# A change to a kernel

A Trainium2 kernel in Tile for eight cores. Each change is traced through the code before it is run; then its result is given, and at the end why.

## The inputs

From the reference program:

~~~python
kernel_name = 'mk_decoder_preln_d1_seqx_r4_babcd8'
~~~

The reference program's inputs, by name, type and shape, before any split over the cores:

~~~text
x: bfloat16 [2, 1024, 256]
ctx_768: bfloat16 [2, 77, 192]
L0_attn_Wq: bfloat16 [256, 256]
L0_attn_Wk: bfloat16 [256, 256]
L0_attn_Wv: bfloat16 [256, 256]
L0_attn_Wo: bfloat16 [256, 256]
L0_attn_pek: bfloat16 [513, 16]
L0_attn_pev: bfloat16 [513, 16]
L0_xattn_Wq: bfloat16 [256, 1024]
L0_xattn_Wk: bfloat16 [192, 1024]
L0_xattn_Wv: bfloat16 [192, 1024]
L0_xattn_Wo: bfloat16 [1024, 256]
L0_xattn_bo: bfloat16 [256]
L0_ffn_wg: bfloat16 [256, 8]
L0_ffn_W: bfloat16 [8, 256, 256]
L0_ffn_b: bfloat16 [8, 256]
~~~

## The kernel

This version passes the check below. Parts that the changes do not touch are left out, as marked.

~~~python
import contextlib
import concourse.bass as bass
import concourse.tile as tile
from concourse import mybir
from concourse.bass import AP
BF = mybir.dt.bfloat16
F32 = mybir.dt.float32
U32 = mybir.dt.uint32
ALU = mybir.AluOpType
ACTF = mybir.ActivationFunctionType
AX = mybir.AxisListType
NEG = -1.0e30
def input_shard_spec():
    return {
        "x": ("core_a", None, None),
        "ctx_768": ("core_a", None, None),
    }
def sap(t, off, dims):
    return AP(t.tensor, t.offset + off, [list(t.ap[0])] + [list(d) for d in dims])
def raw(t):
    return t.tensor if hasattr(t, "tensor") else t
def kernel(tc, ins, outs):
# ... lines 23 to 26 left out
    D = 256
    groups = [list(range(8))]
    with contextlib.ExitStack() as es:
        cst = es.enter_context(tc.tile_pool(name="cst", bufs=1))
        wrk = es.enter_context(tc.tile_pool(name="wrk", bufs=2))
        drm = es.enter_context(tc.tile_pool(name="drm", bufs=1, space=bass.MemoryType.DRAM))
        psA = es.enter_context(tc.tile_pool(name="psA", bufs=1, space=bass.MemoryType.PSUM))
        rot = {"S": 0, "T": 0, "D": 0, "L": 0}
        held = set()
        def turn(k, n):
            v = rot[k]
            while k == "S" and v in held:
                v = (v + 1) % n
            rot[k] = (v + 1) % n
            return v
        def bank(b, dt=F32):
            return psA.tile([128, 512 if dt is F32 else 1024], dt, tag="b%d%s" % (b, "f" if dt is F32 else "h"),
                            name="bk%d" % b, offset=2048 * b)
        def two(s):
            return psA.tile([128, 1024], F32, tag="two%d" % s, name="two%d" % s, offset=4096 * s)
        def ps2():
            return two(turn("S", 3))
        def pair(hold=False):
            s = turn("S", 3)
            if hold:
                held.add(s)
            return bank(2 * s), bank(2 * s + 1)
        def pst():
            return bank(6 + turn("T", 2), BF)
        def pst32():
            return bank(6 + turn("T", 2))
        def pd():
            return two(turn("D", 2))
        spare = [4, 5, 6, 7]
        def pl32():
            return bank(spare[turn("L", len(spare))])
        def plb():
            return bank(spare[turn("L", len(spare))], BF)
        ET = mybir.EngineType
# ... lines 66 to 68 left out
        att_cm = tc.tile_pool(name="att", bufs=1)
# ... lines 70 to 72 left out
        def load(name, shp, src, eng=None):
            t = cst.tile(shp, BF, name=name)
            return t, (eng or nc.sync).dma_start(out=t[:], in_=src)
        pek = ins["L0_attn_pek"]
        pev = ins["L0_attn_pev"]
        x_own = cst.tile([128, 2, D], BF, name="x_own")
        def load_own(a, eng, jj):
            eng.dma_start(out=x_own[:, a, :], in_=AP(raw(x), (jj * 16 + 512 * a) * D, [[64 * D, 8], [D, 16], [1, D]]))
# ... lines 81 to 83 left out
        x_all = cst.tile([128, 8, D], BF, name="x_all")
        xflat = x[0, :, :]
        def load_x(hf):
            nc.sync.dma_start(out=x_all[:, 4 * hf:4 * hf + 4, :],
                              in_=xflat[512 * hf:512 * hf + 512, :].rearrange("(t p) d -> p t d", p=128))
        load_x(0)
        load_x(1)
        PK = drm.tile([400, 16], BF, name="PK")
        nc.sync.dma_start(out=PK[0:63, :], in_=AP(raw(pek), 0, [[0, 63], [1, 16]]))
        nc.sync.dma_start(out=PK[63:391, :], in_=pek[0:328, :])
        wqT = cst.tile([128, 2, D], BF, name="wqT")
        nc.sync.dma_start_transpose(out=wqT[:], in_=ins["L0_attn_Wq"][:, :])
        wkT = cst.tile([128, 2, D], BF, name="wkT")
        nc.sync.dma_start_transpose(out=wkT[:], in_=ins["L0_attn_Wk"][:, :])
        T2 = cst.tile([128, 384], BF, name="T2")
# ... lines 99 to 101 left out
        pev0h, _ = load("pev0h", [128, 1], AP(raw(pev), 0, [[0, 8], [1, 16], [1, 1]]))
        def sel(out, base, pattern, mult, op, fill=0.0):
            nc.gpsimd.affine_select(out=out, in_=out, compare_op=op, fill=fill, base=base, pattern=pattern,
                                    channel_multiplier=mult)
        Qbd = att.tile([128, 2, 16, 16, 8], BF, name="Qbd")
        Qrl = att.tile([128, 2, 2, 16, 8, 8], BF, name="Qrl")
        def mm2(out, lhsT, rhs, start, stop=True):
            for z in range(2):
                nc.tensor.matmul(out=out[64 * z:64 * z + 64], lhsT=lhsT[:, 64 * z:64 * z + 64], rhs=rhs, start=start,
                                 stop=stop, skip_group_check=True)
        def mm1(out, lhsT, rhs, start, stop=True):
            nc.tensor.matmul(out=out, lhsT=lhsT, rhs=rhs, start=start, stop=stop, skip_group_check=True)
        def tr2(out, in_):
            for z in range(2):
                nc.tensor.transpose(out=out[64 * z:64 * z + 64], in_=in_[:, 64 * z:64 * z + 64], identity=ident[:])
        idX = cst.tile([128, 8, 8, 16], BF, name="idX")
        warm = cst.tile([128, 512], BF, name="warm")
        nc.vector.memset(warm[:], 0.0)
        ident = cst.tile([128, 128], BF, name="ident")
# ... lines 121 to 126 left out
        e16 = cst.tile([128, 16], F32, name="e16")
        nc.vector.reduce_sum(out=e16[:], in_=sap(ident, 0, [[1, 16], [16, 8]]), axis=AX.X)
        f8 = cst.tile([128, 8], F32, name="f8")
        nc.vector.reduce_sum(out=f8[:], in_=sap(ident, 0, [[16, 8], [1, 16]]), axis=AX.X)
        bmask = cst.tile([128, 8], BF, name="bmask")
        nc.gpsimd.memset(bmask[:], 1.0)
        mstrip = cst.tile([128, 112], BF, name="mstrip")
# ... lines 134 to 137 left out
        cmask = cst.tile([128, 64], BF, name="cmask")
        nc.gpsimd.tensor_copy(out=cmask[:], in_=mstrip[:, bass.ds(48 - 16 * jj_p, 64)])
        pek0c = cst.tile([128, 1], F32, name="pek0c")
        pek0f = cst.tile([128, 1], F32, name="pek0f")
        nc.gpsimd.tensor_copy(out=pek0f[:], in_=pek0h[:])
        nc.gpsimd.tensor_scalar(out=pek0c[:], in0=pek0f[:], scalar1=0.25, scalar2=None, op0=ALU.mult)
        rm3 = cst.tile([128, 8, 16], F32, name="rm3")
        nc.gpsimd.memset(rm3[:], 1.0)
        sel(rm3[:], 0, [[-1, 8], [-8, 16]], 1, ALU.is_equal)
        rmask = cst.tile([128, 8], F32, name="rmask")
        rowsel = cst.tile([128, 16], BF, name="rowsel")
# ... lines 149 to 151 left out
        zt = cst.tile([128, 16], BF, name="zt")
        nc.gpsimd.memset(zt[:], 0.0)
        DV = drm.tile([512, 16], BF, name="DV")
        nc.gpsimd.dma_start(out=DV[0:128, :], in_=zt[:])
        nc.gpsimd.dma_start(out=DV[384:512, :], in_=zt[:])
        dpev = cst.tile([128, 2, 16], BF, name="dpev")
        Tp = cst.tile([128, 2, 320], BF, name="Tp")
        k2 = cst.tile([128, 8, 154], BF, name="k2")
        woC = cst.tile([128, 4, 256], BF, name="woC")
        eps = cst.tile([128, 1], F32, name="eps")
        nc.vector.memset(eps[:], 1e-5)
        wps = ps2()
        def keep_warm(n):
            for k in range(8 * n):
                nc.tensor.matmul(out=wps[:, 0:64], lhsT=warm[:, 0:128], rhs=warm[:, 0:64], start=True, stop=True)
# ... lines 167 to 169 left out
        NP = 6
        ring = [att.tile([128, 1024], BF, name="P%d" % k) for k in range(NP)]
        Pb = []
        for t, (hh, i) in enumerate(seq):
            n, nb = 64 * (i + 1), (i + 2) // 2
            if T0 <= t < T1 and (hh == 0 or i % 2):
                P = ring[t % NP]
            else:
                P = att.tile([128, nb * 128], BF, name="Q%d" % t)
# ... lines 179 to 181 left out
        def ln_sum(xin, t):
            s6 = wrk.tile([128, 6], F32, tag="bnst", name="bnst", bufs=4)
            nc.vector.bn_stats(out=s6[:], in_=xin[:, t, :])
            return s6
        def ln_var(s6, t, mv):
            nc.vector.bn_aggr(out=mv[:, t, :], in_=s6[:])
        def ln_stat(xin, t, mv):
            ln_var(ln_sum(xin, t), t, mv)
        def ln_rstd(t0, t1, mv, rstd):
            lnv = wrk.tile([128, 8], F32, tag="lnv", name="lnv")
            nc.scalar.activation(out=lnv[:, t0:t1], in_=mv[:, t0:t1, 1], func=ACTF.Ln, bias=eps[:])
            nc.scalar.activation(out=rstd[:, t0:t1], in_=lnv[:, t0:t1], func=ACTF.Exp, scale=-0.5)
        def ln_apply(o, i, mean, rstd):
            nc.vector.tensor_scalar(out=o, in0=i, scalar1=mean, scalar2=rstd, op0=ALU.subtract, op1=ALU.mult)
        def transpose_x(xn, t0, m, xT, ev):
            p = pst()
            for ic in range(2):
                for t in range(m):
                    nc.tensor.transpose(out=p[:, (ic * m + t) * 128:(ic * m + t + 1) * 128],
                                        in_=xn[:, t0 + t, ic * 128:(ic + 1) * 128], identity=ident[:])
            ev(out=xT[:, :, t0 * 128:(t0 + m) * 128],
               in_=p[:, 0:2 * m * 128].rearrange("p (c t) -> p c t", c=2))
        mvo = cst.tile([128, 2, 2], F32, name="mvo")
        rso = cst.tile([128, 2], F32, name="rso")
        xo = cst.tile([128, 2, D], BF, name="xo")
        mva = cst.tile([128, 8, 2], F32, name="mva")
        rsa = cst.tile([128, 8], F32, name="rsa")
        nma = cst.tile([128, 8], F32, name="nma")
        xa = cst.tile([128, 8, D], BF, name="xa")
        xaT = cst.tile([128, 2, 1024], BF, name="xaT")
        xoT = cst.tile([128, 2, 256], BF, name="xoT")
        qT = cst.tile([128, 2, 256], BF, name="qT")
        kT = cst.tile([128, 2, 1024], BF, name="kT")
        def hot(p, n):
            for _ in range(n):
                nc.tensor.matmul(out=p[:, 0:512], lhsT=warm[:, 0:128], rhs=warm[:], start=True, stop=True)
        def transpose_g(t0):
            p = pst()
            for ic in range(2):
                for t in range(2):
                    tr2(p[:, (ic * 2 + t) * 128:(ic * 2 + t + 1) * 128], xa[:, t0 + t, ic * 128:(ic + 1) * 128])
            nc.scalar.copy(out=xaT[:, :, t0 * 128:(t0 + 2) * 128],
                           in_=p[:, 0:512].rearrange("p (c t) -> p c t", c=2))
            yield
        def apply_x(t, act=False):
            if act:
                nc.scalar.activation(out=xa[:, t, :], in_=x_all[:, t, :], func=ACTF.Identity,
                                     bias=nma[:, t:t + 1], scale=rsa[:, t:t + 1])
            else:
                ln_apply(xa[:, t, :], x_all[:, t, :], mva[:, t, 0:1], rsa[:, t:t + 1])
        def negmean_x(t0, t1):
            n = t1 - t0
            nc.vector.scalar_tensor_tensor(out=nma[:, t0:t0 + n], in0=mva[:, t0:t0 + n, 0], scalar=-1.0,
                                           in1=rsa[:, t0:t0 + n], op0=ALU.mult, op1=ALU.mult)
        def keys(hh, k0, k1, heat=0):
            pk = pst32()
            hot(pk, heat)
            for ic in range(2):
                mm2(pk[:, 0:k1 - k0], wkT[:, ic, hh * 128:(hh + 1) * 128], xaT[:, ic, k0:k1], ic == 0, ic == 1)
            yield
            nc.scalar.activation(out=kT[:, hh, k0:k1], in_=pk[:, 0:k1 - k0], func=ACTF.Identity, bias=pek0c[:], scale=0.25)
        def q_block(hh, i0, i1, eng):
            eng.tensor_tensor(out=Qbd[:, hh, i0:i1].rearrange("p i r h -> p (i r) h"),
                              in0=sap(qT, hh * 256 + i0 * 16, [[1, 16 * (i1 - i0)], [0, 8]]),
                              in1=sap(bmask, 0, [[0, 16 * (i1 - i0)], [1, 8]]), op=ALU.mult)
        def q_rel(h0, ps):
            for h in range(h0, h0 + 4):
                mm2(ps[:, (h - h0) * 256:(h - h0 + 1) * 256], idX[:, h].rearrange("p a b -> p (a b)"), qT[:, 0, :], True)
        def q_mask(h0, i0, i1):
            n = i1 - i0
            for rho in range(2):
                nc.vector.tensor_tensor(out=Qrl[:, rho, 0, i0:i1, :, h0:h0 + 4],
                                        in0=sap(qr[h0 // 4], i0 * 16 + rho * 8, [[16, n], [1, 8], [256, 4]]),
                                        in1=sap(bmask, 7, [[0, n], [-1, 8], [0, 4]]), op=ALU.mult)
# ... lines 256 to 289 left out
        nc.scalar.copy(out=qT[:].rearrange("p a b -> p (a b)"), in_=pq[:])
# ... lines 291 to 321 left out
        PT = att.tile([128, 9 * 16, 128], BF, name="PT")
        Ls = [cst.tile([128, 16], F32, name="Ls%d" % hh) for hh in range(2)]
        rsb = cst.tile([128, 16, 4, 16], BF, name="rsb")
        csb = cst.tile([128, 2, 2, 256], BF, name="csb")
        vsb = cst.tile([128, 8 * 256 + 32], BF, name="vsb")
        gbuf = cst.tile([128, 6 * 256 + 32], BF, name="gbuf")
        st = {}
        def pt_at(hh, kb, i):
            return (kb * 16 + i if hh == 0 else (8 - kb) * 16 + 15 - i) * 128
        def half():
            if "half" in st:
                return st.pop("half")
            s = turn("S", 3)
            st["half"] = 2 * s + 1
            return 2 * s
        def scores(t, heat=0):
            hh, i = seq[t]
            n = 64 * (i + 1)
            if n <= 512:
                b = half()
                S = bank(b)
            else:
                b = None
                S = ps2()
# ... lines 346 to 364 left out
        def rowmax(t):
            hh, i = seq[t]
            n = 64 * (i + 1)
            nm = wrk.tile([128, 1], F32, tag="nm", name="nm", bufs=4)
            nc.vector.tensor_reduce(out=nm[:], in_=st[t][:, 0:n], axis=AX.X, op=ALU.max, negate=True)
            st[t] = (st[t], nm)
        def expo(t):
            hh, i = seq[t]
            n = 64 * (i + 1)
            S, nm = st[t]
            P = Pb[t]
            nc.scalar.activation(out=P[:, 0:n], in_=S[:, 0:n], func=ACTF.Exp, bias=nm[:],
                                 accum_out=Ls[hh][:, i:i + 1])
            st[t] = P
        def transp(t):
            hh, i = seq[t]
            nb = (i + 2) // 2
            P = st[t]
            if T0 <= t < T1:
                nc.sync.dma_start_transpose(
                    out=sap(PT, pt_at(hh, 0, i), [[(1 - 2 * hh) * 2048, nb], [1, 128]]), in_=P[:, 0:nb * 128])
                return
            tp = bank(st["bank", t], BF) if t >= 30 else pst()
            for kb in range(nb):
                if t >= 28:
                    nc.tensor.transpose(out=tp[:, kb * 128:(kb + 1) * 128], in_=P[:, kb * 128:(kb + 1) * 128],
                                        identity=ident[:])
                else:
                    tr2(tp[:, kb * 128:(kb + 1) * 128], P[:, kb * 128:(kb + 1) * 128])
            st[t] = tp
        def evac(t):
            hh, i = seq[t]
            nb = (i + 2) // 2
            if T0 <= t < T1:
                return
            tp = st.pop(t)
            nc.vector.tensor_copy(out=sap(PT, pt_at(hh, 0, i), [[(1 - 2 * hh) * 2048, nb], [1, 128]]),
               in_=tp[:, 0:nb * 128].rearrange("p (b q) -> p b q", q=128))
        sg = {}
        def content(hh, CR, g, kbs, first, lo=0, hi=16, base=None):
            base = g * 256 if base is None else base
            for kb in kbs:
                i0 = max(2 * kb, lo)
                for c in range(4):
                    h1 = g * 4 + c
                    h = hh * 8 + h1
                    nc.tensor.matmul(out=CR[32 * c:32 * c + 32, base + 16 * i0:base + 16 * hi],
                                     lhsT=vsb[:, kb * 256 + h * 16:kb * 256 + h * 16 + 32],
                                     rhs=sap(PT, pt_at(hh, kb, i0) + h1, [[(1 - 2 * hh) * 128, hi - i0], [8, 16]]),
                                     start=(first and kb == kbs[0]), stop=True, skip_group_check=True)
# ... lines 415 to 431 left out
        def rt_view(t, o, m):
            return t[:, o:o + 64 * m].rearrange("p (a m s h) -> p a m s h", a=4, m=m, s=2)
        zs = [cst.tile([128, 1024], F32, name="zs%d" % hh) for hh in range(2)]
        rL = [cst.tile([128, 16], F32, name="rL%d" % hh) for hh in range(2)]
        dC = [cst.tile([128, 16, 16], BF, name="dC%d" % hh) for hh in range(2)]
        dR = [cst.tile([128, 16, 8], BF, name="dR%d" % hh) for hh in range(2)]
        def inv_l(hh, lo, hi):
            nc.vector.reciprocal(out=rL[hh][:, lo:hi], in_=Ls[hh][:, lo:hi])
        def diag_l(hh, lo, hi, eng):
            n = hi - lo
            eng.tensor_tensor(out=dC[hh][:, lo:hi, :], in0=sap(rL[hh], lo, [[1, n], [0, 16]]),
                              in1=sap(rowsel, 0, [[0, n], [1, 16]]), op=ALU.mult)
            eng.tensor_tensor(out=dR[hh][:, lo:hi, :], in0=sap(rL[hh], lo, [[1, n], [0, 8]]),
                              in1=sap(rmask, 0, [[0, n], [1, 8]]), op=ALU.mult)
        def norm_c(hh, Z, lo, hi, mm=mm2):
            for g in range(2):
                mm(Z[:, g * 256 + lo * 16:g * 256 + hi * 16],
                    sg["selC"][:, 4 * g:4 * g + 4, :].rearrange("p a b -> p (a b)"),
                    dC[hh][:, lo:hi].rearrange("p a b -> p (a b)"), True)
        def norm_r(hh, Z, lo, hi, mm=mm2):
            for r4 in range(4):
                mm(Z[:, r4 * 128 + lo * 8:r4 * 128 + hi * 8],
                    sg["selR"][:, 4 * r4:4 * r4 + 4, :].rearrange("p a b -> p (a b)"),
                    dR[hh][:, lo:hi].rearrange("p a b -> p (a b)"), True)
        def zcols(t, o, lo, hi):
            return sap(t, o + lo * 16, [[256, 2], [1, (hi - lo) * 16]])
        def zrows(t, o, lo, hi):
            return sap(t, o + lo * 8, [[128, 4], [1, (hi - lo) * 8]])
        def finish_con(hh, C, co, cs, lo, hi):
            nc.vector.tensor_tensor(out=csb[:, hh, :, lo * 16:hi * 16], in0=sap(C, co, [[cs, 2], [1, (hi - lo) * 16]]),
                                    in1=zcols(zs[hh], 0, lo, hi), op=ALU.mult)
        def finish_rel(hh, R, ro, rs, lo, hi, h0=0, h1=8):
            n = hi - lo
            nc.vector.tensor_tensor(out=sap(rsb, hh * 512 + h0 * 64 + lo, [[16, 4], [1, n], [64, h1 - h0]]),
                                    in0=sap(R, ro + h0, [[rs, 4], [8, n], [1, h1 - h0]]),
                                    in1=sap(zs[hh], 512 + lo * 8 + h0, [[128, 4], [8, n], [1, h1 - h0]]), op=ALU.mult)
        def finish_values(hh, C, co, cs, R, ro, rs, lo, hi):
            finish_con(hh, C, co, cs, lo, hi)
            finish_rel(hh, R, ro, rs, lo, hi)
        def values0():
# ... lines 472 to 475 left out
            Z = pst32()
# ... lines 477 to 480 left out
            Z = pst32()
# ... lines 482 to 485 left out
            CC, CR = pst32(), pst32()
# ... lines 487 to 500 left out
        def values_in(k0):
            pv = pst32()
            for kb in range(2):
                for ic in range(2):
                    mm2(pv[:, kb * 256:(kb + 1) * 256], xaT[:, ic, (k0 + kb) * 128:(k0 + kb + 1) * 128],
                        W["wvT"][:, ic, :], ic == 0, ic == 1)
            yield
            (nc.scalar.copy, nc.vector.tensor_copy)[k0 // 2 % 2](out=vsb[:, k0 * 256:(k0 + 2) * 256], in_=pv[:])
        QR1 = wrk.tile([128, 8, 256], BF, tag="QR1", name="QR1", bufs=1)
        def rel_half1(h0):
            ps = pst32()
            for h in range(h0, h0 + 2):
                mm2(ps[:, (h - h0) * 256:(h - h0 + 1) * 256], idX[:, h].rearrange("p a b -> p (a b)"), qT[:, 1, :], True)
            yield
            (nc.scalar.copy, nc.vector.tensor_copy)[h0 // 2 % 2](out=QR1[:, h0:h0 + 2, :].rearrange("p a b -> p (a b)"), in_=ps[:])
        def rel_mask1():
            for i4 in range(12, -1, -4):
                q_block(1, i4, i4 + 4, nc.gpsimd)
                for rho in range(2):
                    nc.gpsimd.tensor_tensor(out=Qrl[:, rho, 1, i4:i4 + 4],
                                            in0=sap(QR1, i4 * 16 + rho * 8, [[16, 4], [1, 8], [256, 8]]),
                                            in1=sap(bmask, 7, [[0, 4], [-1, 8], [0, 8]]), op=ALU.mult)
        W = {}
        wfT = cst.tile([128, 2, 8, 256], BF, name="wfT")
        WD = drm.tile([256, 256], BF, name="WD")
        def late_loads():
            for nm in ("wv", "wo"):
                W[nm + "T"] = cst.tile([128, 2, D], BF, name=nm + "T")
# ... lines 529 to 533 left out
            W["ctx_n"] = cst.tile([77, 192], BF, name="ctx_n")
            nc.sync.dma_start(out=W["ctx_n"][:], in_=ctx[0, :, :])
            for nm in ("L0_xattn_Wk", "L0_xattn_Wv"):
                yield
                t = cst.tile([128, 2, 1024], BF, name=nm)
# ... lines 539 to 541 left out
        def late_loads2():
            W["wq2"], _ = load("wq2", [128, 2, 1024], ins["L0_xattn_Wq"].rearrange("(c p) o -> p c o", p=128))
            W["wg"], _ = load("wg", [128, 2, 8], ins["L0_ffn_wg"].rearrange("(c p) e -> p c e", p=128))
            W["bff"], _ = load("bff", [8, 256], ins["L0_ffn_b"][:, :])
            bo = ins["L0_xattn_bo"]
            W["bo_b"], _ = load("bo_b", [128, 256], AP(raw(bo), 0, [[0, 128], [1, 256]]))
            W["wo2"], _ = load("wo2", [128, 8, 256], ins["L0_xattn_Wo"].rearrange("(c p) f -> p c f", p=128))
        def tables():
            selR = cst.tile([128, 16, 32], BF, name="selR")
            nc.gpsimd.tensor_copy(out=selR[:], in_=sap(rowsel, 0, [[1, 16], [0, 32]]))
            selC = cst.tile([128, 8, 32], BF, name="selC")
            nc.gpsimd.tensor_copy(out=selC[:], in_=sap(rmask, 0, [[1, 8], [0, 32]]))
            sg.update(rowsel=rowsel, selR=selR, selC=selC)
            nc.gpsimd.memset(gbuf[:, 1536:1568], 0.0)
            nc.gpsimd.dma_start(out=gbuf[:, 0:1536].rearrange("p (w e) -> p w e", w=6),
                                in_=AP(DV.tensor, DV.offset + (768 - 256 * jj_p), [[16, 128], [1024, 6], [1, 256]]))
        def wo_tables():
            for c in range(4):
                nc.sync.dma_start(out=woC[32 * c:32 * c + 16, :, :],
                                  in_=AP(WD.tensor, WD.offset + c * 16 * 256, [[256, 16], [64 * 256, 4], [1, 256]]))
                nc.sync.dma_start(out=woR[32 * c:32 * c + 16, :, :],
                                  in_=AP(WD.tensor, WD.offset, [[256, 16], [16 * 256, 16], [1, 256]]))
        def ctx_tables():
            ctx_n = W["ctx_n"]
            tp = pst()
            ctxT = cst.tile([128, 2, 77], BF, name="ctxT")
            W.update(ctxT=ctxT)
            nc.tensor.transpose(out=tp[:, 0:77], in_=ctx_n[:, 0:128], identity=ident[0:77, 0:77])
            nc.tensor.transpose(out=tp[0:64, 128:205], in_=ctx_n[:, 128:192], identity=ident[0:77, 0:77])
            yield
            nc.scalar.copy(out=ctxT[:, 0, :], in_=tp[:, 0:77])
            nc.scalar.copy(out=ctxT[0:64, 1, :], in_=tp[0:64, 128:205])
        def ctx_keys(p0, b=None):
            ctxT, wk2 = W["ctxT"], W["L0_xattn_Wk"]
            pk = pst32() if b is None else bank(b)
            for pr in range(p0, p0 + 2):
                o = (pr - p0) * 128
                mm2(pk[:, o:o + 77], wk2[:, 0, pr * 128:(pr + 1) * 128], ctxT[:, 0, :], True, False)
                mm2(pk[:, o:o + 77], wk2[0:64, 1, pr * 128:(pr + 1) * 128], ctxT[0:64, 1, :], False)
            yield
            pkv = pk[:].rearrange("p (a b) -> p a b", b=128)
            for e in range(2):
                nc.scalar.mul(out=k2[64 * e:64 * e + 64, p0:p0 + 2, 77 * e:77 * e + 77],
                              in_=pkv[64 * e:64 * e + 64, 0:2, 0:77], mul=0.125)
        v2 = cst.tile([77, 16, 65], BF, name="v2")
        nc.gpsimd.memset(v2[:, :, 64:65], 1.0)
        def ctx_values(nn, b=None, ev=nc.scalar.copy):
            ctxT, wv2 = W["ctxT"], W["L0_xattn_Wv"]
            pv = pst32() if b is None else bank(b)
            nc.tensor.matmul(out=pv[0:77, :], lhsT=ctxT[:, 0, :], rhs=wv2[:, 0, nn * 512:(nn + 1) * 512],
                             start=True, stop=False)
            nc.tensor.matmul(out=pv[0:77, :], lhsT=ctxT[0:64, 1, :], rhs=wv2[0:64, 1, nn * 512:(nn + 1) * 512],
                             start=False, stop=True)
            yield
            ev(out=v2[:, nn * 8:nn * 8 + 8, 0:64], in_=pv[0:77, :].rearrange("p (h d) -> p h d", d=64))
        def order_tables():
            myk = cst.tile([128, 8, 16], F32, name="myk")
# ... lines 599 to 601 left out
            kp = cst.tile([128, 1], F32, name="kp")
            kdiv = cst.tile([128, 8], F32, name="kdiv")
            nc.gpsimd.iota(kdiv[:], pattern=[[48, 8]], base=0, channel_multiplier=1,
                           allow_small_or_imprecise_dtypes=True)
            kdm = cst.tile([128, 8], F32, name="kdm")
# ... lines 607 to 611 left out
            ktab = cst.tile([128, 8, 8], F32, name="ktab")
# ... lines 613 to 616 left out
            kk = cst.tile([128, 8], F32, name="kk")
            nc.gpsimd.tensor_copy(out=kk[:], in_=ktab[:].rearrange("p c k -> p (c k)")[:, bass.ds(8 * pid_p, 8)])
            nc.gpsimd.tensor_scalar(out=kk[:], in0=kk[:], scalar1=kp[:], scalar2=None, op0=ALU.add)
            bef = cst.tile([128, 8, 128], BF, name="bef")
# ... lines 621 to 625 left out
            b8 = cst.tile([128, 8], F32, name="b8")
            nc.gpsimd.memset(b8[:], 0.0)
            nc.gpsimd.memset(b8[:, 4:8], 1.0)
            b1 = cst.tile([128, 1], F32, name="b1")
            nc.gpsimd.tensor_copy(out=b1[:], in_=b8[:, bass.ds(pid_p, 1)])
            B1 = cst.tile([128, 128], BF, name="B1")
            nc.gpsimd.tensor_copy(out=B1[:], in_=sap(b1, 0, [[0, 128]]))
            ones = cst.tile([128, 128], BF, name="ones")
            nc.gpsimd.memset(ones[:], 1.0)
            iota8 = cst.tile([128, 8], U32, name="iota8")
# ... lines 636 to 638 left out
            Pm = cst.tile([128, 4, 2, 128], BF, name="Pm")
# ... lines 640 to 647 left out
        def woR_zero():
            nc.gpsimd.memset(woR[:].bitcast(U32), 0)
        woR = cst.tile([128, 16, 256], BF, name="woR")
        CR1 = None
        Z1 = None
        def values1(t):
            nonlocal CR1, Z1
            if t == 28:
                CR1 = pair(True)
            if t == 29:
                inv_l(1, 4, 16)
                diag_l(1, 4, 16, nc.gpsimd)
            if t == 30 or t == 31:
                content(1, CR1[0], t - 30, [2, 3, 4, 5, 6, 7], t == 30)
# ... lines 662 to 681 left out
        def rmasks():
            nc.vector.reduce_sum(out=rmask[:], in_=rm3[:], axis=AX.X)
        def once(f, *a):
            f(*a)
            return iter(())
        def step():
            active[:] = [g for g in active if next(g, "end") != "end"]
        active = [late_loads()]
        step()
# ... lines 691 to 696 left out
        for t in range(33):
# ... lines 698 to 702 left out
                expo(t)
            step()
            if t == 32:
                transp(31)
                Z1 = pair(True)
                inv_l(1, 0, 4)
                diag_l(1, 0, 4, nc.vector)
                norm_c(1, Z1[0], 0, 16, mm1)
                norm_r(1, Z1[1], 0, 16, mm1)
                evac(31)
                nc.scalar.copy(out=zs[1][:, 0:512], in_=Z1[0][:])
                nc.scalar.copy(out=zs[1][:, 512:1024], in_=Z1[1][:])
            elif t == 31:
                transp(30)
                evac(30)
            elif t >= 26:
                transp(t - 2)
                evac(t - 2)
                if t == 30:
                    transp(29)
                    evac(29)
            elif 0 < t < 25:
                transp(t - 1)
                evac(t - 1)
            active += [f() for f in fill.get(t, ())]
            step()
            values1(t)
        while active:
            step()
        acc1 = [pst32(), pst32()]
        def wo_bias(a):
            for ic in range(2):
                nc.tensor.matmul(out=acc1[a][:, 0:256], lhsT=sap(pev0h, 0, [[0, 128]]),
                                 rhs=W["woT"][:, ic, :], start=False, stop=True, skip_group_check=True)
        def wo_con(a):
            for hg in range(4):
                nc.tensor.matmul(out=acc1[a][:, 0:256], lhsT=csb[:, hg // 2, hg % 2, a * 128:(a + 1) * 128],
                                 rhs=woC[:, hg, :], start=(hg == 0), stop=True, skip_group_check=True)
        for g in range(2):
            content(1, CR1[0], g, [0, 1], False)
        for r4 in range(4):
            relat(1, rt_view(CR1[1], 0, 8), r4, 0, 8, r4 == 0)
# ... lines 745 to 749 left out
        def wo_rel():
            for h0 in range(8):
                for h in (h0, h0 + 8):
                    hh = h // 8
                    for c in range(4):
                        nc.tensor.matmul(out=yr[c][64 * hh:64 * hh + 64, 0:256],
                                         lhsT=rsb[32 * c:32 * c + 32, h].rearrange("p a b -> p (a b)"),
                                         rhs=woR[32 * c:32 * c + 32, h, :],
                                         start=(h0 == 0), stop=True, skip_group_check=True)
        wo_con(0)
        wo_bias(0)
        wo_rel()
        wo_con(1)
        ysb = [cst.tile([128, 256], BF, name="ysb%d" % c) for c in range(4)]
        for c in range(4):
            (nc.vector.tensor_copy, nc.scalar.copy)[c % 2](out=ysb[c][:], in_=yr[c][:, 0:256])
        late_g = []
        x1 = cst.tile([128, 2, 256], F32, name="x1")
        mv2 = cst.tile([128, 2, 2], F32, name="mv2")
        rs2 = cst.tile([128, 2], F32, name="rs2")
        xn2 = cst.tile([128, 2, 256], BF, name="xn2")
        xn2T = [cst.tile([128, 2, 128], BF, name="xn2T%d" % a) for a in range(2)]
        for a in range(2):
            if a:
                wo_bias(1)
            for c in range(4):
                nc.tensor.matmul(out=acc1[a][:, 0:256], lhsT=W["Pm"][:, c, a, :],
                                 rhs=ysb[c][:], start=False, stop=True, skip_group_check=True)
        late_g.append(ctx_keys(4, 2))
        next(late_g[-1])
        late_g.append(ctx_keys(6, 3))
        next(late_g[-1])
        late_g.append(ctx_values(1, 1, nc.vector.tensor_copy))
        next(late_g[-1])
        def x1_add(a):
            nc.vector.tensor_tensor(out=x1[:, a, :], in0=x_own[:, a, :], in1=acc1[a][:, 0:256], op=ALU.add)
        x1_add(0)
        b0 = ln_sum(x1, 0)
        ln_var(b0, 0, mv2)
        x1_add(1)
        ln_rstd(0, 1, mv2, rs2)
        next(late_g[0], None)
        b1 = ln_sum(x1, 1)
        ln_apply(xn2[:, 0, :], x1[:, 0, :], mv2[:, 0, 0:1], rs2[:, 0:1])
        ln_var(b1, 1, mv2)
        ln_rstd(1, 2, mv2, rs2)
        pool_order.__exit__(None, None, None)
        att_cm.__exit__(None, None, None)
        late = es.enter_context(tc.tile_pool(name="late", bufs=1, reuse_waits="tile"))
        def ln_T(xn, xnT, a, b, ev):
            p = bank(b, BF)
            for ic in range(2):
                nc.tensor.transpose(out=p[:, ic * 128:(ic + 1) * 128], in_=xn[:, a, ic * 128:(ic + 1) * 128],
                                    identity=ident[:])
            ev(out=xnT[a][:].rearrange("p c t -> p (c t)"), in_=p[:, 0:256])
        q2 = [late.tile([128, 8, 128], BF, name="q2_%d" % a) for a in range(2)]
        def x_q(a, o0, b, ev):
            p = bank(b)
            for oc in range(4):
                for ic in range(2):
                    nc.tensor.matmul(out=p[:, oc * 128:(oc + 1) * 128],
                                     lhsT=W["wq2"][:, ic, (o0 + oc) * 128:(o0 + oc + 1) * 128],
                                     rhs=xn2T[a][:, ic, :], start=(ic == 0), stop=(ic == 1))
            qp[a, o0] = p
            if ev:
                x_qev(a, o0, ev)
        qp = {}
        def x_qev(a, o0, ev):
            ev(out=q2[a][:, o0:o0 + 4, :].rearrange("p a b -> p (a b)"), in_=qp[a, o0][:])
        x1b = late.tile([128, 2, 256], F32, name="x1b")
        nc.gpsimd.tensor_tensor(out=x1b[:], in0=x1[:], in1=sap(W["bo_b"], 0, [[0, 2], [1, 256]]), op=ALU.add)
        nm2 = [[late.tile([128, 128], BF, name="nm2%d%d" % (a, h)) for h in range(2)] for a in range(2)]
        for a in range(2):
            for h in range(2):
                nc.gpsimd.memset(nm2[a][h][:].bitcast(U32), 0)
        nmT = [[late.tile([128, 128], BF, name="nmT%d%d" % (a, h)) for h in range(2)] for a in range(2)]
        p2T = [[late.tile([77, 8, 128], BF, name="p2T%d%d" % (a, h)) for h in range(2)] for a in range(2)]
        a2 = [late.tile([128, 16, 64], BF, name="a2_%d" % a) for a in range(2)]
        a2T = [late.tile([128, 8, 128], BF, name="a2T%d" % a) for a in range(2)]
        rden = late.tile([128, 2, 16], F32, name="rden")
        x2 = late.tile([128, 2, 256], F32, name="x2")
        def x_max(a, half, b2):
            p = two(b2)
            for k in range(4):
                o = (k // 2) * 512 + (k % 2) * 154
                nc.tensor.matmul(out=p[:, o:o + 154], lhsT=q2[a][:, 4 * half + k, :], rhs=k2[:, 4 * half + k, :],
                                 start=True, stop=True)
            nc.vector.tensor_reduce(out=nm2[a][half][:, 0:8].rearrange("p (x y) -> p x y", x=2),
                                    in_=sap(p, 0, [[512, 2], [77, 4], [1, 77]]), axis=AX.X, op=ALU.max, negate=True)
        def x_maxT(a, half, b, ev):
            tp = bank(b, BF)
            nc.tensor.transpose(out=tp[:, 0:128], in_=nm2[a][half][:], identity=ident[:])
            ev(out=nmT[a][half][:], in_=tp[:, 0:128])
        def xcol(h1):
            return (h1 % 2) * 512 + (h1 // 2) * 128
        def x_qk(a, half, b2, heat=0):
            ps = two(b2)
            hot(ps, heat)
            for h1 in range(8):
                h = half * 8 + h1
                e = h % 2
                nc.tensor.matmul(out=ps[0:77, xcol(h1):xcol(h1) + 128],
                                 lhsT=k2[64 * e:64 * e + 64, h // 2, 77 * e:77 * e + 77],
                                 rhs=q2[a][64 * e:64 * e + 64, h // 2, :], start=(h1 < 2), stop=True,
                                 skip_group_check=True)
            return ps
        def x_exp(a, half, ps):
            for h1 in range(8):
                h = half * 8 + h1
                nc.tensor.matmul(out=ps[0:77, xcol(h1):xcol(h1) + 128], lhsT=sap(ident, h1, [[0, 77]]),
                                 rhs=nmT[a][half][:], start=False, stop=True, skip_group_check=True)
            nc.scalar.activation(out=p2T[a][half][:].rearrange("p (h e) q -> p e h q", e=2),
                                 in_=ps[0:77, :].rearrange("p (e h q) -> p e h q", e=2, h=4), func=ACTF.Exp)
        def x_av(a, h0, h1, b, heat=0):
            p = bank(b)
            hot(p, heat)
            for h in range(h0, h1):
                nc.tensor.matmul(out=p[:, (h - h0) * 65:(h - h0 + 1) * 65], lhsT=p2T[a][h // 8][:, h % 8, :],
                                 rhs=v2[:, h, :], start=True, stop=True)
            yield
            n = h1 - h0
            pv = p[:, 0:n * 65].rearrange("p (h d) -> p h d", d=65)
            nc.vector.reciprocal(out=rden[:, a, h0:h1], in_=pv[:, :, 64])
            nc.vector.tensor_tensor(out=a2[a][:, h0:h1, :], in0=pv[:, :, 0:64],
                                    in1=sap(rden, a * 16 + h0, [[1, n], [0, 64]]), op=ALU.mult)
        def x_aT(a, p0, p1, b, ev):
            p = bank(b, BF)
            for pr in range(p0, p1):
                nc.tensor.transpose(out=p[:, (pr - p0) * 128:(pr - p0 + 1) * 128],
                                    in_=a2[a][:, 2 * pr:2 * pr + 2, :].rearrange("p h d -> p (h d)"), identity=ident[:])
            yield
            ev(out=a2T[a][:, p0:p1, :].rearrange("p a b -> p (a b)"), in_=p[:, 0:(p1 - p0) * 128])
        def x_out(a, b, heat=0):
            p = bank(b)
            hot(p, heat)
            for pr in range(8):
                nc.tensor.matmul(out=p[:, 0:256], lhsT=a2T[a][:, pr, :], rhs=W["wo2"][:, pr, :],
                                 start=(pr == 0), stop=(pr == 7))
            yield
            nc.vector.tensor_tensor(out=x2[:, a, :], in0=x1b[:, a, :], in1=p[:, 0:256], op=ALU.add)
        mv3 = cst.tile([128, 2, 2], F32, name="mv3")
        rs3 = cst.tile([128, 2], F32, name="rs3")
        xn3 = cst.tile([128, 2, 256], BF, name="xn3")
        xn3T = [cst.tile([128, 2, 128], BF, name="xn3T%d" % a) for a in range(2)]
        oh = cst.tile([128, 2, 8], BF, name="oh")
        ohf = [cst.tile([128, 8], F32, name="ohf%d" % a) for a in range(2)]
        lg = {}
        gate = cst.tile([128, 2], F32, name="gate")
        mx = [cst.tile([128, 8], F32, name="mx%d" % a) for a in range(2)]
        ix = [cst.tile([128, 8], U32, name="ix%d" % a) for a in range(2)]
        def moe_logits(a, b):
            plg = lg[a] = bank(b)
            for ic in range(2):
                nc.tensor.matmul(out=plg[:, 0:8], lhsT=xn3T[a][:, ic, :], rhs=W["wg"][:, ic, :],
                                 start=(ic == 0), stop=(ic == 1))
        def moe_top(a):
            nc.vector.max(out=mx[a][:], in_=lg[a][:, 0:8])
            nc.vector.max_index(out=ix[a][:], in_max=mx[a][:], in_values=lg[a][:, 0:8])
            for o in (oh[:, a, :], ohf[a][:]):
                nc.vector.tensor_tensor(out=o, in0=W["iota8"][:], in1=sap(ix[a], 0, [[0, 8]]), op=ALU.is_equal)
        def moe_gate(a):
            nmx = wrk.tile([128, 1], F32, tag="nmx", name="nmx")
            ex = wrk.tile([128, 8], F32, tag="ex", name="ex")
            sm = wrk.tile([128, 1], F32, tag="sm", name="sm")
            nc.vector.tensor_scalar(out=nmx[:], in0=mx[a][:, 0:1], scalar1=-1.0, scalar2=None, op0=ALU.mult)
            nc.scalar.activation(out=ex[:], in_=lg[a][:, 0:8], func=ACTF.Exp, bias=nmx[:], accum_out=sm[:])
            nc.vector.reciprocal(out=gate[:, a:a + 1], in_=sm[:])
        ys = [[late.tile([128, 2, 256], BF, name="ys%d%d" % (a, e)) for e in range(4)] for a in range(2)]
        fp = {}
        def moe_ffn(a, e2, b):
            p = fp[a, e2] = bank(b)
            for ic in range(2):
                nc.tensor.matmul(out=p[:], lhsT=xn3T[a][:, ic, :],
                                 rhs=wfT[:, ic, 2 * e2:2 * e2 + 2, :].rearrange("p a b -> p (a b)"),
                                 start=(ic == 0), stop=(ic == 1))
        def moe_take(a, e2, on_act):
            p = fp.pop((a, e2))
            if on_act:
                for e in range(2):
                    nc.scalar.mul(out=ys[a][e2][:, e, :], in_=p[:, e * 256:(e + 1) * 256],
                                  mul=ohf[a][:, 2 * e2 + e:2 * e2 + e + 1])
            else:
                nc.vector.tensor_tensor(out=ys[a][e2][:], in0=p[:].rearrange("p (e f) -> p e f", e=2),
                                        in1=sap(ohf[a], 2 * e2, [[1, 2], [0, 256]]), op=ALU.mult)
        vcopy, acopy = nc.vector.tensor_copy, nc.scalar.copy
        def end(*gs):
            for g in gs:
                next(g, None)
        def begin(g):
            next(g)
            return g
        ln_T(xn2, xn2T, 0, 4, acopy)
        ln_apply(xn2[:, 1, :], x1[:, 1, :], mv2[:, 1, 0:1], rs2[:, 1:2])
        end(late_g[1])
        x_q(0, 0, 6, acopy)
        end(late_g[2])
        ln_T(xn2, xn2T, 1, 5, vcopy)
        x_q(0, 4, 7, acopy)
        x_max(0, 0, 1)
        x_q(1, 0, 4, acopy)
        x_max(0, 1, 0)
        x_q(1, 4, 5, None)
        x_maxT(0, 0, 4, acopy)
        x_qev(1, 4, acopy)
        s00 = x_qk(0, 0, 1)
        x_max(1, 0, 3)
        x_maxT(0, 1, 4, acopy)
        x_exp(0, 0, s00)
        x_max(1, 1, 2)
        s01 = x_qk(0, 1, 0)
        x_exp(0, 1, s01)
        v0 = begin(x_av(0, 0, 6, 2))
        x_maxT(1, 0, 6, vcopy)
        x_maxT(1, 1, 7, vcopy)
        end(v0)
        s10 = x_qk(1, 0, 2)
        x_exp(1, 0, s10)
        v0 = begin(x_av(0, 6, 12, 3))
        s11 = x_qk(1, 1, 3)
        x_exp(1, 1, s11)
        end(v0)
        end(begin(x_av(0, 12, 16, 0)))
        end(begin(x_aT(0, 0, 6, 1, acopy)))
        hot(bank(2), 1)
        v0 = begin(x_av(1, 0, 6, 2))
        t1 = begin(x_aT(0, 6, 8, 3, acopy))
        end(v0)
        end(t1)
        v0 = begin(x_av(1, 6, 12, 4))
        v1 = begin(x_av(1, 12, 16, 5))
        o0 = begin(x_out(0, 0))
        end(v0)
        end(begin(x_aT(1, 0, 3, 6, acopy)))
        end(v1)
        end(begin(x_aT(1, 3, 6, 1, acopy)))
        end(o0)
        t1 = begin(x_aT(1, 6, 8, 7, vcopy))
        b0 = ln_sum(x2, 0)
        end(t1)
        ln_var(b0, 0, mv3)
        o1 = begin(x_out(1, 3))
        ln_rstd(0, 1, mv3, rs3)
        hot(bank(2), 1)
        ln_apply(xn3[:, 0, :], x2[:, 0, :], mv3[:, 0, 0:1], rs3[:, 0:1])
        ln_T(xn3, xn3T, 0, 0, acopy)
        hot(bank(2), 2)
        end(o1)
        b1 = ln_sum(x2, 1)
        moe_logits(0, 1)
        ln_var(b1, 1, mv3)
        moe_ffn(0, 0, 4)
        moe_top(0)
        ln_rstd(1, 2, mv3, rs3)
        moe_ffn(0, 1, 5)
        moe_take(0, 0, True)
        ln_apply(xn3[:, 1, :], x2[:, 1, :], mv3[:, 1, 0:1], rs3[:, 1:2])
        ln_T(xn3, xn3T, 1, 6, vcopy)
        moe_gate(0)
        moe_ffn(0, 2, 0)
        moe_logits(1, 7)
        moe_top(1)
        ohall = cst.tile([128, 8, 16], BF, name="ohall")
# ... lines 1012 to 1016 left out
        gT = cst.tile([8, 2, 128], BF, name="gT")
        accs = [bank(6), bank(7)]
        def moe_sum(a):
            acc = accs[a]
            nc.tensor.matmul(out=acc[:, 0:256], lhsT=gT[:, a, :], rhs=W["bff"][:], start=True, stop=False)
            for e in range(8):
                nc.tensor.matmul(out=acc[:, 0:256], lhsT=ident[:], rhs=ys[a][e // 2][:, e % 2, :], start=False,
                                 stop=(e == 7))
        moe_ffn(0, 3, 2)
        moe_take(0, 1, False)
        moe_take(0, 2, True)
        moe_gate(1)
        moe_take(0, 3, False)
        moe_ffn(1, 0, 3)
        moe_ffn(1, 1, 1)
        moe_take(1, 0, True)
        tp = bank(6, BF)
        for a in range(2):
            nc.tensor.transpose(out=tp[0:8, a * 128:(a + 1) * 128], in_=oh[:, a, :], identity=ident[:])
        nc.scalar.copy(out=gT[:].rearrange("p a b -> p (a b)"), in_=tp[0:8, 0:256])
# ... lines 1037 to 1042 left out
        bef, B1, ones = W["bef"], W["B1"], W["ones"]
# ... lines 1044 to 1055 left out
        lt = cst.tile([128, 2, 8], F32, name="lt")
        ls = cst.tile([128, 2], F32, name="ls")
        keep = cst.tile([128, 2], F32, name="keep")
        ob = [late.tile([128, 256], BF, name="ob%d" % a) for a in range(2)]
# ... lines 1060 to 1067 left out
        every = late.tile([128, 4096], BF, name="every")
# ... lines 1069 to 1082 left out
~~~

## The check

Each version is built for the chip and then run in the instruction-level simulator with its race detector on. The run must end, and the outputs must be finite and agree with the reference within bounds. A version can fail by a data race, a semaphore race, a deadlock, NaN or inf, wrong values, a read of memory that it has not written, or a refusal by the build. The simulator fills memory that was never written with NaN and refuses most reads of bytes that still belong to an earlier tile. Tile gives a tile its slot at its first write; tiles of one tag take their slots in the order in which the code first writes them, while other ready work may be reordered; a deadlock over slots is found when the kernel is built.

## Change 1, to the kernel above

~~~diff
--- before.py
+++ after.py
@@ -191,6 +191,12 @@
             lnv = wrk.tile([128, 8], F32, tag="lnv", name="lnv")
             nc.scalar.activation(out=lnv[:, t0:t1], in_=mv[:, t0:t1, 1], func=ACTF.Ln, bias=eps[:])
             nc.scalar.activation(out=rstd[:, t0:t1], in_=lnv[:, t0:t1], func=ACTF.Exp, scale=-0.5)
+        nhalf = cst.tile([128, 1], F32, name="nhalf")
+        nc.gpsimd.memset(nhalf[:], -0.5)
+        def ln_rstd_pool(t0, t1, mv, rstd):
+            ve = wrk.tile([128, 8], F32, tag="ve", name="ve")
+            nc.gpsimd.tensor_scalar(out=ve[:, t0:t1], in0=mv[:, t0:t1, 1], scalar1=1e-5, scalar2=None, op0=ALU.add)
+            nc.gpsimd.tensor_tensor(out=rstd[:, t0:t1], in0=ve[:, t0:t1], in1=nhalf[:], op=ALU.pow)
         def ln_apply(o, i, mean, rstd):
             nc.vector.tensor_scalar(out=o, in0=i, scalar1=mean, scalar2=rstd, op0=ALU.subtract, op1=ALU.mult)
         def transpose_x(xn, t0, m, xT, ev):
@@ -703,18 +709,18 @@
                 expo(t)
             step()
             if t == 32:
-                transp(31)
                 Z1 = pair(True)
-                inv_l(1, 0, 4)
-                diag_l(1, 0, 4, nc.vector)
                 norm_c(1, Z1[0], 0, 16, mm1)
                 norm_r(1, Z1[1], 0, 16, mm1)
-                evac(31)
                 nc.scalar.copy(out=zs[1][:, 0:512], in_=Z1[0][:])
                 nc.scalar.copy(out=zs[1][:, 512:1024], in_=Z1[1][:])
             elif t == 31:
                 transp(30)
                 evac(30)
+                transp(31)
+                inv_l(1, 0, 4)
+                diag_l(1, 0, 4, nc.vector)
+                evac(31)
             elif t >= 26:
                 transp(t - 2)
                 evac(t - 2)
@@ -729,15 +735,19 @@
             values1(t)
         while active:
             step()
-        acc1 = [pst32(), pst32()]
+        acc = bank(7)
+        acc1 = [acc[:, 0:256], acc[:, 256:512]]
+        for a in range(2):
+            nc.tensor.matmul(out=acc1[a], lhsT=ident[:], rhs=x_own[:, a, :], start=(a == 0), stop=True,
+                             skip_group_check=True)
         def wo_bias(a):
             for ic in range(2):
-                nc.tensor.matmul(out=acc1[a][:, 0:256], lhsT=sap(pev0h, 0, [[0, 128]]),
+                nc.tensor.matmul(out=acc1[a], lhsT=sap(pev0h, 0, [[0, 128]]),
                                  rhs=W["woT"][:, ic, :], start=False, stop=True, skip_group_check=True)
         def wo_con(a):
             for hg in range(4):
-                nc.tensor.matmul(out=acc1[a][:, 0:256], lhsT=csb[:, hg // 2, hg % 2, a * 128:(a + 1) * 128],
-                                 rhs=woC[:, hg, :], start=(hg == 0), stop=True, skip_group_check=True)
+                nc.tensor.matmul(out=acc1[a], lhsT=csb[:, hg // 2, hg % 2, a * 128:(a + 1) * 128],
+                                 rhs=woC[:, hg, :], start=False, stop=True, skip_group_check=True)
         for g in range(2):
             content(1, CR1[0], g, [0, 1], False)
         for r4 in range(4):
@@ -764,7 +774,6 @@
         for c in range(4):
             (nc.vector.tensor_copy, nc.scalar.copy)[c % 2](out=ysb[c][:], in_=yr[c][:, 0:256])
         late_g = []
-        x1 = cst.tile([128, 2, 256], F32, name="x1")
         mv2 = cst.tile([128, 2, 2], F32, name="mv2")
         rs2 = cst.tile([128, 2], F32, name="rs2")
         xn2 = cst.tile([128, 2, 256], BF, name="xn2")
@@ -773,7 +782,7 @@
             if a:
                 wo_bias(1)
             for c in range(4):
-                nc.tensor.matmul(out=acc1[a][:, 0:256], lhsT=W["Pm"][:, c, a, :],
+                nc.tensor.matmul(out=acc1[a], lhsT=W["Pm"][:, c, a, :],
                                  rhs=ysb[c][:], start=False, stop=True, skip_group_check=True)
         late_g.append(ctx_keys(4, 2))
         next(late_g[-1])
@@ -781,18 +790,15 @@
         next(late_g[-1])
         late_g.append(ctx_values(1, 1, nc.vector.tensor_copy))
         next(late_g[-1])
-        def x1_add(a):
-            nc.vector.tensor_tensor(out=x1[:, a, :], in0=x_own[:, a, :], in1=acc1[a][:, 0:256], op=ALU.add)
-        x1_add(0)
+        x1 = acc[:].rearrange("p (a d) -> p a d", a=2)
         b0 = ln_sum(x1, 0)
         ln_var(b0, 0, mv2)
-        x1_add(1)
-        ln_rstd(0, 1, mv2, rs2)
+        ln_rstd_pool(0, 1, mv2, rs2)
+        b1 = ln_sum(x1, 1)
+        ln_var(b1, 1, mv2)
+        ln_rstd_pool(1, 2, mv2, rs2)
+        ln_apply(xn2[:, 0, :], x1[:, 0, :], mv2[:, 0, 0:1], rs2[:, 0:1])
         next(late_g[0], None)
-        b1 = ln_sum(x1, 1)
-        ln_apply(xn2[:, 0, :], x1[:, 0, :], mv2[:, 0, 0:1], rs2[:, 0:1])
-        ln_var(b1, 1, mv2)
-        ln_rstd(1, 2, mv2, rs2)
         pool_order.__exit__(None, None, None)
         att_cm.__exit__(None, None, None)
         late = es.enter_context(tc.tile_pool(name="late", bufs=1, reuse_waits="tile"))
@@ -816,8 +822,6 @@
         qp = {}
         def x_qev(a, o0, ev):
             ev(out=q2[a][:, o0:o0 + 4, :].rearrange("p a b -> p (a b)"), in_=qp[a, o0][:])
-        x1b = late.tile([128, 2, 256], F32, name="x1b")
-        nc.gpsimd.tensor_tensor(out=x1b[:], in0=x1[:], in1=sap(W["bo_b"], 0, [[0, 2], [1, 256]]), op=ALU.add)
         nm2 = [[late.tile([128, 128], BF, name="nm2%d%d" % (a, h)) for h in range(2)] for a in range(2)]
         for a in range(2):
             for h in range(2):
@@ -836,8 +840,8 @@
                                  start=True, stop=True)
             nc.vector.tensor_reduce(out=nm2[a][half][:, 0:8].rearrange("p (x y) -> p x y", x=2),
                                     in_=sap(p, 0, [[512, 2], [77, 4], [1, 77]]), axis=AX.X, op=ALU.max, negate=True)
-        def x_maxT(a, half, b, ev):
-            tp = bank(b, BF)
+        def x_maxT(a, half, b, ev, o=0):
+            tp = bank(b, BF)[:, o:]
             nc.tensor.transpose(out=tp[:, 0:128], in_=nm2[a][half][:], identity=ident[:])
             ev(out=nmT[a][half][:], in_=tp[:, 0:128])
         def xcol(h1):
@@ -880,13 +884,13 @@
             yield
             ev(out=a2T[a][:, p0:p1, :].rearrange("p a b -> p (a b)"), in_=p[:, 0:(p1 - p0) * 128])
         def x_out(a, b, heat=0):
-            p = bank(b)
-            hot(p, heat)
+            p = acc1[a]
+            nc.tensor.matmul(out=p, lhsT=W["ones"][0:1, :], rhs=W["bo_b"][0:1, :], start=False, stop=True,
+                             skip_group_check=True)
             for pr in range(8):
-                nc.tensor.matmul(out=p[:, 0:256], lhsT=a2T[a][:, pr, :], rhs=W["wo2"][:, pr, :],
-                                 start=(pr == 0), stop=(pr == 7))
-            yield
-            nc.vector.tensor_tensor(out=x2[:, a, :], in0=x1b[:, a, :], in1=p[:, 0:256], op=ALU.add)
+                nc.tensor.matmul(out=p, lhsT=a2T[a][:, pr, :], rhs=W["wo2"][:, pr, :], start=False, stop=True,
+                                 skip_group_check=True)
+            yield
         mv3 = cst.tile([128, 2, 2], F32, name="mv3")
         rs3 = cst.tile([128, 2], F32, name="rs3")
         xn3 = cst.tile([128, 2, 256], BF, name="xn3")
@@ -944,7 +948,7 @@
         x_q(0, 0, 6, acopy)
         end(late_g[2])
         ln_T(xn2, xn2T, 1, 5, vcopy)
-        x_q(0, 4, 7, acopy)
+        x_q(0, 4, 0, acopy)
         x_max(0, 0, 1)
         x_q(1, 0, 4, acopy)
         x_max(0, 1, 0)
@@ -960,7 +964,7 @@
         x_exp(0, 1, s01)
         v0 = begin(x_av(0, 0, 6, 2))
         x_maxT(1, 0, 6, vcopy)
-        x_maxT(1, 1, 7, vcopy)
+        x_maxT(1, 1, 6, vcopy, 128)
         end(v0)
         s10 = x_qk(1, 0, 2)
         x_exp(1, 0, s10)
@@ -983,26 +987,27 @@
         end(v1)
         end(begin(x_aT(1, 3, 6, 1, acopy)))
         end(o0)
-        t1 = begin(x_aT(1, 6, 8, 7, vcopy))
-        b0 = ln_sum(x2, 0)
+        t1 = begin(x_aT(1, 6, 8, 4, vcopy))
+        b0 = ln_sum(x1, 0)
         end(t1)
         ln_var(b0, 0, mv3)
         o1 = begin(x_out(1, 3))
-        ln_rstd(0, 1, mv3, rs3)
+        ln_rstd_pool(0, 1, mv3, rs3)
         hot(bank(2), 1)
-        ln_apply(xn3[:, 0, :], x2[:, 0, :], mv3[:, 0, 0:1], rs3[:, 0:1])
+        ln_apply(xn3[:, 0, :], x1[:, 0, :], mv3[:, 0, 0:1], rs3[:, 0:1])
         ln_T(xn3, xn3T, 0, 0, acopy)
         hot(bank(2), 2)
         end(o1)
-        b1 = ln_sum(x2, 1)
+        b1 = ln_sum(x1, 1)
+        nc.scalar.copy(out=x2[:].rearrange("p a d -> p (a d)"), in_=acc[:])
         moe_logits(0, 1)
         ln_var(b1, 1, mv3)
         moe_ffn(0, 0, 4)
         moe_top(0)
-        ln_rstd(1, 2, mv3, rs3)
+        ln_rstd_pool(1, 2, mv3, rs3)
         moe_ffn(0, 1, 5)
         moe_take(0, 0, True)
-        ln_apply(xn3[:, 1, :], x2[:, 1, :], mv3[:, 1, 0:1], rs3[:, 1:2])
+        ln_apply(xn3[:, 1, :], x1[:, 1, :], mv3[:, 1, 0:1], rs3[:, 1:2])
         ln_T(xn3, xn3T, 1, 6, vcopy)
         moe_gate(0)
         moe_ffn(0, 2, 0)
~~~

### Trace

1. Inventory, in diff order.
 - `nhalf` and `ln_rstd_pool`: a [128,1] F32 constant, a new `wrk` tag `ve`, and two gpsimd instructions per call.
 - Score loop: `transp(31)`, `inv_l`, `diag_l` and `evac(31)` move from t == 32 to t == 31.
 - `acc = bank(7)` replaces two `pst32()` tiles. `acc1[0]` and `acc1[1]` are its columns 0:256 and 256:512, seeded with `x_own` through `ident`; `wo_bias`, `wo_con` and the `Pm` matmuls accumulate there.
 - SBUF `x1`, `x1_add` and `x1b` go; `x1` becomes a view of `acc`. The `ln_rstd` calls on `mv2` and on `mv3` go to Pool.
 - `x_maxT` gains column offset `o`.
 - `x_out` accumulates into `acc1[a]`, with `bo_b` through a one-row matmul against `W["ones"]`.
 - Bank moves: `x_q(0, 4, 7)` to 0, `x_maxT(1, 1, 7)` to bank 6 at column 128, `x_aT(1, 6, 8, 7)` to 4.
 - LN3 reads `x1`; a scalar copy fills `x2` from `acc`.

2. `ln_rstd_pool`. Are its operands legal for Pool? `mv[:, t0:t1, 1]`, `ve`, `nhalf` and `rstd` are all SBUF tiles, so the rule that GpSimd has no PSUM access is kept. Every call spans one column, 0:1 or 1:2, so `in1=nhalf[:]` of [128,1] matches the [128,1] output. `nhalf` is filled by a memset before any read. (var + 1e-5)^-0.5 equals exp(-0.5 ln(var + 1e-5)). The Trainium skill does not say whether `pow` runs on this engine; that stays a residual doubt.

3. Moved tail of the score loop. Is P[31] written before `transp(31)` at t = 31? The line `expo(t)` comes earlier in the same trip; its guard is partly left out, but t = 31 is the last score tile. `expo` sets `st[31] = P` and writes the last `Ls` column, so `inv_l(1, 0, 4)` follows all `expo` calls in code order. `transp(31)` takes `bank(st["bank", 31], BF)`; that key is set in `scores`, partly left out. `evac(31)` follows `transp(31)`. At t = 32, `norm_c` and `norm_r` read `dC` and `dR` in full, and columns 0:4 were produced one trip earlier. The order holds on the printed lines.

4. The seed. Do the accumulate bits come out right with only one `start=True`? The a = 0 matmul writes 128 partitions, so its flag clears the bits of all of bank 7 in four quadrants, then sets columns 0:256. The a = 1 matmul has `start=False` on columns 256:512; their bits are clear, so it overwrites. Page PSUM of the Trainium skill gives this as a valid idiom for disjoint columns. Later matmuls into `acc1` all have `start=False` and add; `wo_con` lost its `start=(hg == 0)`, as it must, because it would have cleared the bits of the other half. Reading the partial sum with `bn_stats` and then adding `x_out` onto it is also legal, since the bits stay set. This demands that nothing else writes bank 7 until the last read of `x1`.

5. `x_out` operands. `W["ones"][0:1, :]` is [1,128] BF and `W["bo_b"][0:1, :]` is [1,256] BF: K = 1, M = 128, N = 256, adding the bias once to every row. `bo_b` is loaded in `late_loads2`; `W["ones"]` is also taken by `bef, B1, ones = W["bef"], W["B1"], W["ones"]`, its store being in left-out lines. After `yield` nothing remains, and `end` calls `next(g, None)`, which returns quietly. `b` and `heat` are now unused.

6. Lifetime of `acc`. First write: the seed after the `while active` loop. Accessors in code order: `wo_con`, `wo_bias`, `Pm`, `ln_sum(x1, 0)`, `ln_sum(x1, 1)`, both `xn2` applies, then `x_out(0, 0)`, `ln_sum(x1, 0)`, `x_out(1, 3)`, `ln_apply(xn3[:, 0, :], ...)`, `ln_sum(x1, 1)`, the copy to `x2`, and last `ln_apply(xn3[:, 1, :], ...)`. Its bytes are 2048 * 7 = 14336 to 16384 per partition. Who else takes them in that span?

7. Single-bank users. `x_q(0, 4, 0)` uses bank 0 and is evacuated by `acopy` before `x_max(0, 1, 0)` takes banks 0 and 1. `x_maxT(1, 1, 6, vcopy, 128)` stays in bank 6. `x_aT(1, 6, 8, 4, vcopy)` uses bank 4 after `end(v0)` has read the `x_av(1, 6, 12, 4)` result. `moe_logits(1, 7)` and `accs = [bank(6), bank(7)]` come after the last `x1` read in code. None of these blocks.

8. Double-bank users. `two(s)` has `offset=4096 * s` and 1024 F32, 4096 bytes. s = 0, 1, 2 give banks 0-1, 2-3, 4-5; s = 3 gives 12288 to 16384, banks 6 and 7. The diff leaves `x_max(1, 0, 3)` and `s11 = x_qk(1, 1, 3)` as they were. In `x_max`, k = 2 and 3 write columns 512:666 and 666:820 of that tile, which are columns 0:308 of bank 7: over `acc1[0]` and part of `acc1[1]`. `x_qk` writes columns from 512 up to 1024, all of bank 7, with `start=(h1 < 2)` clearing the bits of that bank on its quadrants. Formerly `acc1` was finished by then, because `x1_add` had moved the sum to SBUF.

9. What does Tile do with the overlap? `bank` and `two` reuse the same bytes at explicit offsets throughout, so a new tile's first write has to wait until overlapping earlier tiles are released, and a release depends on all accessors of the tile. `two(3)` in `x_max(1, 0, 3)` therefore waits for `acc`, whose accessors include `x_out(1, 3)`. That needs `a2T[1]`, from `a2[1]`, from `x_av(1, ...)`, from `p2T[1]`, from `x_exp(1, 0, s10)`, which reads `nmT[1][0]`, transposed from `nm2[1][0]`, which the `tensor_reduce` in `x_max(1, 0, 3)` writes. The chain returns to its own start. Reordering ready work cannot break it, since each link is a data dependency.

10. The remaining links. `s11` on `two(3)` forms a second cycle: it needs bank 7, while `x_out(1, 3)` needs `p2T[1][1]` from `s11`. `x_aT(1, 0, 3, 6)` uses bank 6 alone and adds nothing.

11. Weighing. The cycle through `x_max(1, 0, 3)` is certain on every schedule and is met when slots are assigned at build, ahead of any simulation. Were the overlap not waited for, the residual sum would be overwritten, giving a read of another tile's bytes or wrong values. An objection to `pow` is possible but unsupported. The forecast is a deadlock over the PSUM slot of bank 7, found by the build.

Verdict before the run: it deadlocks (chance of passing: 3 in 100).

### Result

The version deadlocked.

~~~text
concourse.bass_interp.DeadlockException: Deadlock detected!
Tile two3_1857 (needed by I-1858, InstMatmult from kernel.py::839) is waiting for a slot of tag 'two3' (without tag= or offset=, a tile's tag is its name) of pool 'psA' (bufs=1); live tiles on the bytes of that tag's free slots: bk7_1476.
If tiles on the same bytes must be live at the same time, give one of them other bytes, for example with offset= or a larger ring window.
Core 0, ins I-1859, InstMatmult from kernel.py::839 deadlocked waiting for instruction I-1858, InstMatmult from kernel.py::839 to start in instruction I-1859
Core 0, ins I-1860, InstMatmult from kernel.py::839 deadlocked waiting for instruction I-1858, InstMatmult from kernel.py::839 to start in instruction I-1860
Core 0, ins I-1862, InstTensorReduce from kernel.py::841 deadlocked waiting for instruction I-1859, InstMatmult from kernel.py::839 to complete in instruction I-1862
Core 0, ins I-1862, InstTensorReduce from kernel.py::841 deadlocked waiting for instruction I-1861, InstMatmult from kernel.py::839 to complete in instruction I-1862
Core 0, ins I-1862, InstTensorReduce from kernel.py::841 deadlocked waiting for instruction I-1860, Inst
~~~

## Trying a fix

Steps 8 to 10 found it: `two3_1857` is the tile of `x_max(1, 0, 3)`, with its matmuls at line 839 and reduce at 841, and `bk7_1476` is `acc`. Both `two(3)` uses must leave bank 7; `two(0)` has no later reader outstanding at either place.

~~~diff
--- before.py
+++ after.py
@@ -957,5 +957,5 @@
         x_qev(1, 4, acopy)
         s00 = x_qk(0, 0, 1)
-        x_max(1, 0, 3)
+        x_max(1, 0, 0)
         x_maxT(0, 1, 4, acopy)
         x_exp(0, 0, s00)
@@ -970,5 +970,5 @@
         x_exp(1, 0, s10)
         v0 = begin(x_av(0, 6, 12, 3))
-        s11 = x_qk(1, 1, 3)
+        s11 = x_qk(1, 1, 0)
         x_exp(1, 1, s11)
         end(v0)
~~~

Banks 0 and 1 carry in turn `x_max(0, 1, 0)`, `x_max(1, 0, 0)`, `s01`, `s11`, then `x_av(0, 12, 16, 0)` and `x_aT(0, 0, 6, 1, acopy)`; each is fully read in code before the next writes, so waits point only backwards. No printed tile then overlaps `acc` before its last read. The risk left is a fault the deadlock hid: `pow` on Pool, the moved tail at t = 31, or a left-out use of `x1`. Chance of passing: 87 in 100.

The patched version passed the check.

The patched version passes, so both `two(3)` users can leave bank 7 and the doubts about `pow` and the moved tail did not come true in the check; it was not run on a chip. The patch cures the fault for the check. It adds waits, among them that of `s01` for the reduce of `x_max(1, 0, 0)`. No run tested either hunk alone.

## Why change 1 failed

The deciding rule, from the code's explicit offsets and Tile's slot waits, is that tiles on the same bytes cannot be live together: the later tile's first write waits for the last use of the earlier tile. If that last use depends on the later tile, the wait never ends.

Before the change `x1_add` moved the sum to SBUF and `x_out` had its own bank, so bank 7 was free by then.

On a chip. The build stops while the instructions are being ordered, so no program exists and nothing reaches a chip.

The trace in hindsight. The forecast of change 1 was right. Steps 8 and 9 decided it.

Step 8 says `x_qk` writes "all of bank 7"; it writes all 512 columns but only `ps[0:77]`, 77 of 128 partitions. Its column numbers for `x_max` recount.

Step 9 says "each link is a data dependency"; the link from `two(3)` to `acc` is a wait for a slot. Its conclusion stands, because `x_max(1, 0, 3)` reads `q2[1]`, which is computed from `acc` by way of `xn2`, so `acc` always takes its bytes first.

Step 10's second cycle, through `x_qk(1, 1, 3)`, is real in the code, but the printed part of the message, which is cut off, names only the first; the patched version has neither.

The patched version keeps `pow` on Pool, the shared-bank seed and the one-row bias matmul, which settles those doubts for the check only. Step 3 leaned on left-out lines for `seq` and `st["bank", 31]`, and step 5 for the store of `W["ones"]`.

To carry over. When the life of a tile placed by offset, such as a PSUM accumulator, is stretched over later stages, list every later tile whose byte range overlaps its bytes, double-bank tiles under other names included, and follow whether any remaining accessor of the long-lived tile depends on one of them.
